# Prologue reordering: the first group's value projection moves to the f banks and runs ahead of the scores, with the three engine orders rearranged to match

A Trainium2 kernel in raw Bass, reviewed for correctness before it was run.

## The reference

~~~python
import numpy as np
import jax
import jax.numpy as jnp
def _softmax(x, axis=-1):
    return jax.nn.softmax(x, axis=axis)
def _gelu(x):
    return jax.nn.gelu(x, approximate=True)
def _silu(x):
    return jax.nn.silu(x)
def _sigmoid(x):
    return jax.nn.sigmoid(x)
def _layernorm(x, axis=-1, eps=1e-05):
    m = jnp.mean(x, axis=axis, keepdims=True)
    v = jnp.var(x, axis=axis, keepdims=True)
    return (x - m) / jnp.sqrt(v + eps)
def _scatter_add(tgt, idx, src, axis=0):
    return tgt.at[idx].add(src)
def _segment_sum(src, seg, n):
    return jax.ops.segment_sum(src, seg, n)
kernel_name = 'mk_seq_preln_d1_jaxref_r4_40e712'
def setup_inputs(seed: int=0):
    np.random.seed(seed)
    _w = jnp.asarray
    def _L0_attn_setup():
        import jax, jax.numpy as jnp
        import numpy as np
        B, N, D, F = (4, 1024, 256, 64)
        LN_EPS = 1e-05
        ATTN_EPS = 1e-06
        def _layer_norm(x, w, b):
            mu = jnp.mean(x, axis=-1, keepdims=True)
            var = jnp.var(x, axis=-1, keepdims=True)
            return (x - mu) * jax.lax.rsqrt(var + LN_EPS) * w + b
        def _linear(x, w, b):
            return jnp.einsum('bnd,fd->bnf', x, w) + b
        def _causal_linear_attn(Q, K, V, eps=ATTN_EPS):
            b, n, f = K.shape
            d = V.shape[-1]
            Qt = jnp.swapaxes(Q, 0, 1)
            Kt = jnp.swapaxes(K, 0, 1)
            Vt = jnp.swapaxes(V, 0, 1)
            def step(carry, qkv):
                KV, Ks = carry
                q, k, v = qkv
                KV = KV + k[:, :, None] * v[:, None, :]
                Ks = Ks + k
                num = jnp.einsum('bf,bfd->bd', q, KV)
                den = jnp.sum(q * Ks, axis=-1, keepdims=True) + eps
                return ((KV, Ks), num / den)
            init = (jnp.zeros((b, f, d), Q.dtype), jnp.zeros((b, f), Q.dtype))
            _, out = jax.lax.scan(step, init, (Qt, Kt, Vt))
            return jnp.swapaxes(out, 0, 1)
        key = jax.random.key(seed)
        ks = jax.random.split(key, 9)
        s = 0.02
        return {'x': jax.random.normal(ks[0], (B, N, D), dtype=jnp.float32), 'ln1_w': jnp.ones((D,), jnp.float32), 'ln1_b': jnp.zeros((D,), jnp.float32), 'q_w': jax.random.normal(ks[1], (F, D), jnp.float32) * s, 'q_b': jnp.zeros((F,), jnp.float32), 'k_w': jax.random.normal(ks[2], (F, D), jnp.float32) * s, 'k_b': jnp.zeros((F,), jnp.float32), 'v_w': jax.random.normal(ks[3], (D, D), jnp.float32) * s, 'v_b': jnp.zeros((D,), jnp.float32), 'o_w': jax.random.normal(ks[4], (D, D), jnp.float32) * s, 'o_b': jnp.zeros((D,), jnp.float32), 'ln2_w': jnp.ones((D,), jnp.float32), 'ln2_b': jnp.zeros((D,), jnp.float32), 'f1_w': jax.random.normal(ks[5], (4 * D, D), jnp.float32) * s, 'f1_b': jnp.zeros((4 * D,), jnp.float32), 'f2_w': jax.random.normal(ks[6], (D, 4 * D), jnp.float32) * s, 'f2_b': jnp.zeros((D,), jnp.float32)}
    _L0_attn_in = _L0_attn_setup()
    def _L0_ffn_setup():
        import jax, jax.numpy as jnp
        import numpy as np
        EPS = 1e-06
        LN_EPS = 1e-05
        def _absmean_core(W):
            gamma = jnp.mean(jnp.abs(W)) + EPS
            Ws = W / gamma
            Wq = jnp.sign(Ws) * jnp.minimum(jnp.round(jnp.abs(Ws)), 1.0)
            return (Wq, gamma)
        @jax.custom_vjp
        def absmean(W):
            return _absmean_core(W)[0]
        def _absmean_fwd(W):
            Wq, gamma = _absmean_core(W)
            return (Wq, gamma)
        def _absmean_bwd(gamma, g):
            return (g / gamma,)
        absmean.defvjp(_absmean_fwd, _absmean_bwd)
        def layernorm(x, w, b, eps=LN_EPS):
            mu = jnp.mean(x, axis=-1, keepdims=True)
            var = jnp.mean((x - mu) ** 2, axis=-1, keepdims=True)
            return (x - mu) * jax.lax.rsqrt(var + eps) * w + b
        key = jax.random.key(seed)
        k1, k2, k3 = jax.random.split(key, 3)
        d, h = (256, 1024)
        B, T = (8, 512)
        return {'x': jax.random.normal(k1, (B, T, d), jnp.float32), 'W_fc': jax.random.normal(k2, (h, d), jnp.float32), 'ln_w': jnp.ones((h,), jnp.float32), 'ln_b': jnp.zeros((h,), jnp.float32), 'W_proj': jax.random.normal(k3, (d, h), jnp.float32)}
    _L0_ffn_in = _L0_ffn_setup()
    _d = {'L0_attn_x': _L0_attn_in['x'], 'L0_attn_ln1_w': _L0_attn_in['ln1_w'], 'L0_attn_ln1_b': _L0_attn_in['ln1_b'], 'L0_attn_q_w': _L0_attn_in['q_w'], 'L0_attn_q_b': _L0_attn_in['q_b'], 'L0_attn_k_w': _L0_attn_in['k_w'], 'L0_attn_k_b': _L0_attn_in['k_b'], 'L0_attn_v_w': _L0_attn_in['v_w'], 'L0_attn_v_b': _L0_attn_in['v_b'], 'L0_attn_o_w': _L0_attn_in['o_w'], 'L0_attn_o_b': _L0_attn_in['o_b'], 'L0_attn_ln2_w': _L0_attn_in['ln2_w'], 'L0_attn_ln2_b': _L0_attn_in['ln2_b'], 'L0_attn_f1_w': _L0_attn_in['f1_w'], 'L0_attn_f1_b': _L0_attn_in['f1_b'], 'L0_attn_f2_w': _L0_attn_in['f2_w'], 'L0_attn_f2_b': _L0_attn_in['f2_b'], 'L0_ffn_W_fc': _L0_ffn_in['W_fc'], 'L0_ffn_ln_w': _L0_ffn_in['ln_w'], 'L0_ffn_ln_b': _L0_ffn_in['ln_b'], 'L0_ffn_W_proj': _L0_ffn_in['W_proj']}
    _x0 = _d['L0_attn_x']
    _d['L0_attn_x'] = jax.random.normal(jax.random.fold_in(jax.random.key(seed), 1), (8, 512, 256), dtype=_x0.dtype)
    del _x0
    return _d
def reference(L0_attn_x, L0_attn_ln1_w, L0_attn_ln1_b, L0_attn_q_w, L0_attn_q_b, L0_attn_k_w, L0_attn_k_b, L0_attn_v_w, L0_attn_v_b, L0_attn_o_w, L0_attn_o_b, L0_attn_ln2_w, L0_attn_ln2_b, L0_attn_f1_w, L0_attn_f1_b, L0_attn_f2_w, L0_attn_f2_b, L0_ffn_W_fc, L0_ffn_ln_w, L0_ffn_ln_b, L0_ffn_W_proj):
    def _L0_attn_ref(x, ln1_w, ln1_b, q_w, q_b, k_w, k_b, v_w, v_b, o_w, o_b, ln2_w, ln2_b, f1_w, f1_b, f2_w, f2_b):
        import jax, jax.numpy as jnp
        import numpy as np
        B, N, D, F = (4, 1024, 256, 64)
        LN_EPS = 1e-05
        ATTN_EPS = 1e-06
        def _layer_norm(x, w, b):
            mu = jnp.mean(x, axis=-1, keepdims=True)
            var = jnp.var(x, axis=-1, keepdims=True)
            return (x - mu) * jax.lax.rsqrt(var + LN_EPS) * w + b
        def _linear(x, w, b):
            return jnp.einsum('bnd,fd->bnf', x, w) + b
        def _causal_linear_attn(Q, K, V, eps=ATTN_EPS):
            b, n, f = K.shape
            d = V.shape[-1]
            Qt = jnp.swapaxes(Q, 0, 1)
            Kt = jnp.swapaxes(K, 0, 1)
            Vt = jnp.swapaxes(V, 0, 1)
            def step(carry, qkv):
                KV, Ks = carry
                q, k, v = qkv
                KV = KV + k[:, :, None] * v[:, None, :]
                Ks = Ks + k
                num = jnp.einsum('bf,bfd->bd', q, KV)
                den = jnp.sum(q * Ks, axis=-1, keepdims=True) + eps
                return ((KV, Ks), num / den)
            init = (jnp.zeros((b, f, d), Q.dtype), jnp.zeros((b, f), Q.dtype))
            _, out = jax.lax.scan(step, init, (Qt, Kt, Vt))
            return jnp.swapaxes(out, 0, 1)
        x_norm = _layer_norm(x, ln1_w, ln1_b)
        Q = jax.nn.elu(_linear(x_norm, q_w, q_b)) + 1.0
        K = jax.nn.elu(_linear(x_norm, k_w, k_b)) + 1.0
        V = _linear(x_norm, v_w, v_b)
        attn = _causal_linear_attn(Q, K, V)
        attn = _linear(attn, o_w, o_b)
        x = x + attn
        h = _layer_norm(x, ln2_w, ln2_b)
        h = jax.nn.gelu(_linear(h, f1_w, f1_b), approximate=False)
        x = x + _linear(h, f2_w, f2_b)
        return x
    def _L0_ffn_ref(x, W_fc, ln_w, ln_b, W_proj):
        import jax, jax.numpy as jnp
        import numpy as np
        EPS = 1e-06
        LN_EPS = 1e-05
        def _absmean_core(W):
            gamma = jnp.mean(jnp.abs(W)) + EPS
            Ws = W / gamma
            Wq = jnp.sign(Ws) * jnp.minimum(jnp.round(jnp.abs(Ws)), 1.0)
            return (Wq, gamma)
        @jax.custom_vjp
        def absmean(W):
            return _absmean_core(W)[0]
        def _absmean_fwd(W):
            Wq, gamma = _absmean_core(W)
            return (Wq, gamma)
        def _absmean_bwd(gamma, g):
            return (g / gamma,)
        absmean.defvjp(_absmean_fwd, _absmean_bwd)
        def layernorm(x, w, b, eps=LN_EPS):
            mu = jnp.mean(x, axis=-1, keepdims=True)
            var = jnp.mean((x - mu) ** 2, axis=-1, keepdims=True)
            return (x - mu) * jax.lax.rsqrt(var + eps) * w + b
        h = jnp.einsum('btd,hd->bth', x, absmean(W_fc))
        h = jax.nn.gelu(h, approximate=False)
        h = layernorm(h, ln_w, ln_b)
        return jnp.einsum('bth,dh->btd', h, absmean(W_proj))
    x = L0_attn_x
    x = x + _L0_attn_ref(_layernorm(x, axis=-1), L0_attn_ln1_w, L0_attn_ln1_b, L0_attn_q_w, L0_attn_q_b, L0_attn_k_w, L0_attn_k_b, L0_attn_v_w, L0_attn_v_b, L0_attn_o_w, L0_attn_o_b, L0_attn_ln2_w, L0_attn_ln2_b, L0_attn_f1_w, L0_attn_f1_b, L0_attn_f2_w, L0_attn_f2_b)
    x = x + _L0_ffn_ref(_layernorm(x, axis=-1), L0_ffn_W_fc, L0_ffn_ln_w, L0_ffn_ln_b, L0_ffn_W_proj)
    return x
_drawn_inputs = setup_inputs
def setup_inputs(seed=0):
    import zlib
    import numpy as np
    out = dict(_drawn_inputs(seed))
    spreads = {'L0_attn_ln1_w': (1.0, 0.6),
     'L0_attn_ln1_b': (0.0, 0.8),
     'L0_attn_q_b': (0.0, 0.8),
     'L0_attn_k_b': (0.0, 0.8),
     'L0_attn_v_b': (0.0, 0.478),
     'L0_attn_o_b': (0.0, 0.1),
     'L0_attn_ln2_w': (1.0, 0.6),
     'L0_attn_ln2_b': (0.0, 0.8),
     'L0_attn_f1_b': (0.0, 0.382),
     'L0_attn_f2_b': (0.0, 0.1),
     'L0_ffn_ln_w': (1.0, 0.2),
     'L0_ffn_ln_b': (0.0, 0.1)}
    factors = {'L0_attn_q_w': 8.0, 'L0_attn_k_w': 8.0, 'L0_attn_v_w': 6.111, 'L0_attn_o_w': 3.217}
    for name, (base, spread) in spreads.items():
        noise = np.random.default_rng([zlib.crc32(name.encode()), seed]).standard_normal(out[name].shape)
        drawn = base * np.exp(spread * noise) if base else spread * noise
        out[name] = jnp.asarray(drawn.astype(out[name].dtype))
    for name, factor in factors.items():
        out[name] = (out[name] * factor).astype(out[name].dtype)
    return out
~~~

## The kernel before

This version passed the check below.

Parts that the change does not touch are left out, as marked.

~~~python
from contextlib import ExitStack
import concourse.bass as bass
from concourse import mybir
F32 = mybir.dt.float32
F32R = mybir.dt.float32r
ALU = mybir.AluOpType
ACT = mybir.ActivationFunctionType
AXX = mybir.AxisListType.X
P = 128
LN_EPS = 1e-5
ATTN_EPS = 1e-6
ABSMEAN_EPS = 1e-6
RH = 8
RG = 3
def build(nc, x, wqk_d, wv_d, wo_d, f1_d, f2_d, fc_d, pj_d, vec_d, rows_d, out):
    G, N, D = x.shape
    FQ = 64
    T = N // P
    KD = D // P
    H = f1_d.shape[2]
    KH = H // P
    VW = D + 2
    NV = vec_d.shape[1]
    assert (T, KD, KH, NV) == (4, 2, 8, 35)
    def tiles(dram, g, h):
        return dram[g].rearrange("(t p) d -> p t d", p=P)[:, 2 * h:2 * h + 2, :]
    with ExitStack() as ctx:
        def sb(name, shape, dt=F32):
            return ctx.enter_context(nc.sbuf_tensor(name, shape, dt))
        def sem(name):
            return ctx.enter_context(nc.semaphore(name))
        bank = {n: ctx.enter_context(nc.psum_tensor("bank_" + n, [P, 512], F32))
                for n in ("f0", "f1", "y0", "y1", "p", "a0", "a1", "a2")}
        bank_f, bank_y, bank_a = [[bank[c + n] for n in "01"] for c in "fya"]
        bank_p, bank_q = bank["p"], bank["a2"]
        def by_k(b):
            return b[:].rearrange("p (k n) -> p k n", k=KD)
        wqk = [sb("wqk_hi", [P, KD, P], F32R), sb("wqk_lo", [P, KD, P], F32R)]
        wvo = [sb("wvo_hi", [P, KD, D], F32R), sb("wvo_lo", [P, KD, D], F32R)]
        wf1 = [sb("wf1_hi", [P, KD, H], F32R), sb("wf1_lo", [P, KD, H], F32R)]
        wf2 = sb("wf2", [P, KH, D])
        wfc = sb("wfc_t", [P, KD, H], F32R)
        wpj = sb("wpj_t", [P, KH, D], F32R)
        ident = sb("ident", [P, P])
        mean_w = sb("mean_w", [P, P])
        mask = sb("mask", [P, P])
        neg_half = sb("neg_half", [P, 8])
        fence = sb("fence", [P, 1])
        vec = sb("vec", [P, NV])
        ln1w_c, ln1b_c, ln2w_c, ln2b_c, vb_c = [vec[:, 2 * n:2 * n + 2] for n in range(5)]
        qkb_c, f1b_c, ln3w_c, ln3b_c = vec[:, 10:11], vec[:, 11:19], vec[:, 19:27], vec[:, 27:35]
        qk_bias = sb("qk_bias", [P, 1])
        f1_bias = sb("f1_bias", [P, KH])
        abs_sum = sb("abs_sum", [P, 4])
        abs_tot = sb("abs_tot", [P, 2])
        theta = sb("theta", [P, 4])
# ... lines 57 to 117 left out
        def _(sp):
# ... lines 119 to 136 left out
            sp.dma_start(fc_raw, fc_d).then_inc(s["fc_loaded"], 16)
            sp.wait_ge(s["wf1_lo"], 4)
            sp.wait_ge(s["f1b_done"], 1)
            sp.dma_start(pj_raw, pj_d).then_inc(s["pj_loaded"], 16)
# ... lines 141 to 149 left out
        def _(pe):
            def split3(ps, w, r, start, stop, skip=False):
                pe.matmul(ps, w[0], r[0], start=start, stop=False, skip_group_check=skip)
                pe.matmul(ps, w[0], r[1], start=False, stop=False, skip_group_check=skip)
                return pe.matmul(ps, w[1], r[0], start=False, stop=stop, skip_group_check=skip)
            def flip(b, src, h):
# ... lines 156 to 159 left out
                return mm
            def qkb():
                pe.wait_ge(s["wqk_loaded"], 16)
                pe.wait_ge(s["vec_loaded"], 16)
# ... lines 164 to 166 left out
                mm.then_inc(s["qkb_done"], 1)
            def wvo_mm():
                pe.wait_ge(s["wv_loaded"], 16)
                pe.wait_ge(s["wo_loaded"], 16)
# ... lines 171 to 174 left out
                mm.then_inc(s["wvo_done"], 1)
            def bvo():
                pe.wait_ge(s["wide_ready"], 4)
                pe.wait_ge(s["wvo_copied"], 1)
                for n, rhs in enumerate((wo_raw[:, 0, :], wo_raw[:, 1, :], wvo_raw[:, 0, :], wvo_raw[:, 1, :])):
                    mm = pe.matmul(bank_p[:, 0:D], wide[:, n, :], rhs, start=(n == 0), stop=(n == 3))
                mm.then_inc(s["bvo_done"], 1)
            def f1b():
                pe.wait_ge(s["f1_loaded"], 16)
                pe.wait_ge(s["vec_loaded"], 16)
# ... lines 185 to 189 left out
            def theta_sum():
                pe.wait_ge(s["abs_summed"], 4)
                pe.wait_ge(s["wvo_lo"], 2)
                pe.wait_ge(s["sums_w"], 2)
                pe.matmul(bank_y[1][:, 0:4], mean_w[:], abs_sum[:], start=True, stop=True).then_inc(s["theta_sum"], 1)
            def cpj():
                pe.wait_ge(s["tern"], 4)
                pe.wait_ge(s["ln3_hi"], 2)
                pe.wait_ge(s["ln3_lo"], 2)
                pe.wait_ge(s["bo_ready"], 1)
                pe.wait_ge(s["eps_raw_ready"], 1)
# ... lines 201 to 204 left out
            def spread():
# ... lines 206 to 210 left out
                mm.then_inc(s["spread_done"], 1)
            def tu(g, h):
                pe.wait_ge(s["u_ready"], 4 * g + 2 * h + 2)
                if g:
                    pe.wait_ge(s["z2_lo"], 2 * (g - 1) + h + 1)
                else:
                    pe.wait_ge(s["consts"], 2)
                flip(bank_a[h], u, h).then_inc(s["tu_done"], 1)
            def qk_mm(g):
                pe.wait_ge(s["u_lo"], 2 * g + 2)
                if g:
                    pe.wait_ge(s["xa_ready"], 4 * (g - 1) + 4)
                else:
                    pe.wait_ge(s["wqk_lo"], 2)
                for k in range(KD):
                    mm = split3(bank_q[:], [w[:, k, :] for w in wqk], [r[:, k, :] for r in uT],
                                k == 0, k == KD - 1)
                mm.then_inc(s["qk_done"], 1)
            def scores(g):
                pe.wait_ge(s["qk_lo"], 2 * g + 2)
                def block_of(ps, j, q0, q1):
                    pe.matmul(ps, k_stack[:, j * P:(j + 1) * P], q_stack[:, q0:q1], start=True, stop=False)
                    return pe.matmul(ps, k_lo[:, j * P:(j + 1) * P], q_stack[0:FQ, q0:q1], start=False, stop=True)
                for j in range(T):
                    mm = block_of(bank_q[:, j * P:(j + 1) * P], j, j * P, (j + 1) * P)
                mm.then_inc(s["s_done"], 1)
                block_of(bank_a[0][:, 0:3 * P], 0, P, N)
                block_of(bank_a[0][:, 3 * P:N], 2, 3 * P, N).then_inc(s["s_done"], 1)
                block_of(bank_a[1][:, 0:2 * P], 1, 2 * P, N).then_inc(s["s_done"], 1)
            def v_mm(g, h):
                pe.wait_ge(s["ae_lo" if h == 0 else "af_lo"], g + 1)
                if g == 0:
                    pe.wait_ge(s["wvo_lo"], 2)
                for j in range(2):
                    t = 2 * h + j
                    for k in range(KD):
                        mm = split3(bank_a[h][:, j * D:(j + 1) * D], [r[:, k, t * P:(t + 1) * P] for r in uT],
                                    [w[:, k, :] for w in wvo], k == 0, k == KD - 1)
                mm.then_inc(s["v_done"], 1)
            def attend(g, t):
                pe.wait_ge(s["v_lo"], 2 * g + t // 2 + 1)
                if t == 0:
                    pe.wait_ge(s["ad_lo"], g + 1)
                    if g == 0:
                        pe.wait_ge(s["eps_ready"], 1)
                        pe.wait_ge(s["rows_w"], 7)
                if t == 3:
                    pe.wait_ge(s["xa_ready"], 4 * g + 1)
                b = (bank_q, bank_a[0], bank_a[1], bank_q)[t]
                pe.matmul(b[:, 0:VW], ones_row[:], eps_row[:], start=True, stop=False)
                for j in range(t + 1):
                    if j == t:
                        w = [a[:, t * P:(t + 1) * P] for a in ad]
                    elif j == 1:
                        w = [a[:, (t - 2) * P:(t - 1) * P] for a in af]
                    else:
                        c = t - 1 if j == 0 else 3
                        w = [a[:, c * P:(c + 1) * P] for a in ae]
                    mm = split3(b[:, 0:VW], w, [r[:, j, :] for r in v], False, j == t)
                mm.then_inc(s["av_done"], 1)
            def tz2(g, h):
                pe.wait_ge(s["z2_ready"], 4 * g + 2 * h + 2)
                pe.wait_ge(s["xa_ready"], 4 * g + h + 2)
                flip(bank_a[h], z, h).then_inc(s["tz2_done"], 1)
            def f1(g, m):
                if m == 0:
                    pe.wait_ge(s["z2_lo"], 2 * g + 2)
                    if g == 0:
                        pe.wait_ge(s["wf1_lo"], 4)
                        pe.wait_ge(s["qk_bias_ready"], 1)
                if m >= 2:
                    pe.wait_ge(s["h_ready"], 8 * g + m - 1)
# ... lines 283 to 302 left out
            def tz3(g, h):
                pe.wait_ge(s["z3_ready"], 4 * g + 2 * h + 2)
                pe.wait_ge(s["h_ready"], 8 * g + 7 + h)
                flip(bank_f[h], z, h).then_inc(s["tz3_done"], 1)
            def fc(g, t, c):
                pe.wait_ge(s["z3_lo"], 2 * g + max(t // 2, c if t == 0 else 0) + 1)
                if t:
                    pe.wait_ge(s["h3_ready"], 8 * g + 2 * (t - 1) + c + 1)
# ... lines 311 to 328 left out
                mm.then_inc(s["tr_done"], 1)
            def proj(g, h, q):
                pe.wait_ge(s["g_lo"], 16 * g + 2 * (4 * h + q) + 2)
                if q == 0:
                    if g or h:
                        pe.wait_ge(s["out_ready"], 4 * g + 2 * h)
                    else:
                        pe.wait_ge(s["spread_ready"], 1)
                for i in range(2):
                    m = 2 * q + i
                    for t in range(2):
                        for part in range(2):
                            mm = pe.matmul(bank_p[:, t * D:(t + 1) * D],
                                           gr[part][:, (8 * g + 4 * h + q) % RG, i, t * P:(t + 1) * P], wpj[:, m, :],
                                           start=(m == 0 and t == 0 and part == 0), stop=(m == KH - 1 and part == 1),
                                           skip_group_check=True)
                mm.then_inc(s["pj_done"], 1)
            def first():
                qkb(); wvo_mm(); tu(0, 0); tu(0, 1); qk_mm(0); bvo(); f1b(); scores(0); v_mm(0, 0); v_mm(0, 1)
                attend(0, 0); attend(0, 1); attend(0, 2); attend(0, 3); tz2(0, 0); theta_sum(); tz2(0, 1); f1(0, 0)
                f1(0, 1); f1(0, 2); f1(0, 3); f2(0, 0); f2(0, 1); f2(0, 2); tu(1, 0); tu(1, 1); f1(0, 4); cpj()
                qk_mm(1); f2(0, 3); f1(0, 5); spread(); f1(0, 6); f2(0, 4); f2(0, 5); f1(0, 7); scores(1); f2(0, 6)
                f2(0, 7); v_mm(1, 0); v_mm(1, 1); attend(1, 0); attend(1, 1); tz3(0, 0); attend(1, 2); fc(0, 0, 0)
                tz3(0, 1); attend(1, 3); fc(0, 0, 1); fc(0, 1, 0); fc(0, 1, 1); tr(0, 0, 0); fc(0, 2, 0)
                tr(0, 0, 1); fc(0, 2, 1); tr(0, 0, 2); fc(0, 3, 0); proj(0, 0, 0); tr(0, 0, 3); tz2(1, 0)
                fc(0, 3, 1); proj(0, 0, 1); tz2(1, 1); tr(0, 1, 0); proj(0, 0, 2); proj(0, 0, 3)
            def step(g):
                f1(g, 0); tu(g + 1, 0); tr(g - 1, 1, 1); f1(g, 1); f1(g, 2); f1(g, 3); tr(g - 1, 1, 2)
                tr(g - 1, 1, 3); proj(g - 1, 1, 0); f1(g, 4); tu(g + 1, 1); f1(g, 5); f1(g, 6); qk_mm(g + 1)
                f2(g, 0); f2(g, 1); f2(g, 2); f2(g, 3); f2(g, 4); f2(g, 5); scores(g + 1); f1(g, 7); f2(g, 6)
                f2(g, 7); v_mm(g + 1, 0); v_mm(g + 1, 1); proj(g - 1, 1, 1); proj(g - 1, 1, 2); proj(g - 1, 1, 3)
                attend(g + 1, 0); tz3(g, 0); attend(g + 1, 1); tz3(g, 1); attend(g + 1, 2); fc(g, 0, 0); fc(g, 0, 1)
                fc(g, 1, 0); fc(g, 1, 1); attend(g + 1, 3); tr(g, 0, 0); fc(g, 2, 0); tr(g, 0, 1); fc(g, 2, 1)
                tr(g, 0, 2); proj(g, 0, 0); tr(g, 0, 3); tz2(g + 1, 0); fc(g, 3, 0); proj(g, 0, 1); fc(g, 3, 1)
                tz2(g + 1, 1); tr(g, 1, 0); proj(g, 0, 2); proj(g, 0, 3)
            def last():
                f1(6, 0); f1(6, 1); tr(5, 1, 1); tu(7, 0); f1(6, 2); tr(5, 1, 2); f1(6, 3); tu(7, 1); tr(5, 1, 3)
                f1(6, 4); proj(5, 1, 0); f1(6, 5); f1(6, 6); qk_mm(7); f1(6, 7); f2(6, 0); f2(6, 1); f2(6, 2)
                f2(6, 3); f2(6, 4); scores(7); f2(6, 5); f2(6, 6); f2(6, 7); v_mm(7, 0); v_mm(7, 1); proj(5, 1, 1)
                proj(5, 1, 2); proj(5, 1, 3); tz3(6, 0); attend(7, 0); attend(7, 1); attend(7, 2); tz3(6, 1)
                fc(6, 0, 0); attend(7, 3); fc(6, 0, 1); fc(6, 1, 0); fc(6, 1, 1); fc(6, 2, 0); tr(6, 0, 0)
# ... lines 370 to 383 left out
        def _(act):
# ... lines 385 to 390 left out
            def wvo_hi():
                act.wait_ge(s["wvo_done"], 1)
                act.wait_ge(s["vec_loaded"], 16)
                act.activation(wvo_raw.rearrange("p k d -> p (k d)"), bank_y[1][:], ACT.Copy).then_inc(s["wvo_copied"], 1)
                for k in range(KD):
                    act.activation(wvo[0][:, k, :], bank_y[1][:, k * D:(k + 1) * D], ACT.Copy,
                                   scale=ln1w_c[:, k:k + 1]).then_inc(s["wvo_hi"], 1)
            def eps_split():
                act.wait_ge(s["eps_raw_ready"], 1)
                act.wait_ge(s["rows_w"], 7)
                act.activation(eps_row[0:1, :], eps_raw[0:1, :], ACT.Copy).then_inc(s["eps_hi_ready"], 1)
                act.activation(eps_hi[32:33, :], eps_raw[32:33, :], ACT.Copy).then_inc(s["eps_hi_ready"], 1)
            def wf1_hi(n):
                k, half = n // 2, n % 2
                act.wait_ge(s["f1_loaded"], 16)
                act.wait_ge(s["vec_loaded"], 16)
                cols = slice(half * 512, (half + 1) * 512)
                act.activation(wf1[0][:, k, cols], f1_raw[:, k, cols], ACT.Copy,
                               scale=ln2w_c[:, k:k + 1]).then_inc(s["wf1_hi"], 1)
            def abs_part(n):
                raw = (fc_raw, pj_raw)[n // 2][:, n % 2, :]
                act.wait_ge(s[("fc_loaded", "pj_loaded")[n // 2]], 16)
# ... lines 413 to 415 left out
            def ln3_hi():
                act.wait_ge(s["vec_loaded"], 16)
                act.activation(ln3_split[:, :, 0], ln3w_c, ACT.Copy).then_inc(s["ln3_hi"], 1)
                act.activation(ln3_split[:, :, 1], ln3b_c, ACT.Copy).then_inc(s["ln3_hi"], 1)
            def rows():
                act.wait_ge(s["cpj_done"], 1)
                act.activation(pj_rows, bank_p[0:4, 0:D], ACT.Copy).then_inc(s["rows_ready"], 1)
            def spread_copy():
                act.wait_ge(s["spread_done"], 1)
                act.activation(pj_rows_b[:].rearrange("p r d -> p (r d)"), bank_p[:], ACT.Copy).then_inc(s["spread_ready"], 1)
            def normalise(dst, src, n, t, row, ready):
                bias, scale = [a[n][:, row, t:t + 1] if n == 0 else a[n][:, t:t + 1] for a in (sh, rs)]
                act.activation(dst[:, t, :], src[:, t, :], ACT.Identity, bias=bias, scale=scale).then_inc(s[ready], 1)
            def u_norm(g, h):
# ... lines 430 to 432 left out
                for t in (2 * h, 2 * h + 1):
                    normalise(u, x_sb, 0, t, 1, "u_ready")
            def n1(g):
                act.wait_ge(s["ln1_sh"], 2 * g + 2)
                if g:
# ... lines 438 to 441 left out
            def u_hi(g, h):
                act.wait_ge(s["tu_done"], 2 * g + h + 1)
                if g:
                    act.wait_ge(s["v_done"], 2 * (g - 1) + h + 1)
                act.activation(uT[0][:, :, 2 * h * P:(2 * h + 2) * P], by_k(bank_a[h]), ACT.Copy).then_inc(s["u_hi"], 1)
            def qk_exp(g):
                act.wait_ge(s["qk_relu_ready"], g + 1)
                act.activation(bank_q[:], bank_q[:], ACT.Exp, bias=qk_bias[:]).then_inc(s["qk_exp_ready"], 1)
            def qk_hi(g):
                act.wait_ge(s["qk_ready"], g + 1)
                if g:
                    act.wait_ge(s["s_done"], 3 * g)
                act.activation(q_stack[0:FQ, :], bank_q[0:FQ, :], ACT.Copy).then_inc(s["qk_hi"], 1)
                act.activation(k_stack[FQ:P, :], bank_q[FQ:P, :], ACT.Copy).then_inc(s["qk_hi"], 1)
                act.activation(k_stack[0:FQ, :], bank_q[FQ:P, :], ACT.Copy).then_inc(s["qk_hi"], 1)
            def ad_hi(g):
                act.wait_ge(s["ad_masked"], g + 1)
                if g:
                    act.wait_ge(s["av_done"], 4 * g)
                act.activation(ad[0][:], bank_q[:], ACT.Copy).then_inc(s["ad_hi"], 1)
            def ae_hi(g):
                act.wait_ge(s["s_done"], 3 * g + 2)
                if g:
                    act.wait_ge(s["av_done"], 4 * g)
                act.activation(ae[0][:], bank_a[0][:], ACT.Copy).then_inc(s["ae_hi"], 1)
            def af_hi(g):
                act.wait_ge(s["s_done"], 3 * g + 3)
                if g:
                    act.wait_ge(s["av_done"], 4 * g)
                act.activation(af[0][:], bank_a[1][:, 0:2 * P], ACT.Copy).then_inc(s["af_hi"], 1)
            def v_hi(g, h):
                act.wait_ge(s["v_done"], 2 * g + h + 1)
                if g:
                    act.wait_ge(s["av_done"], 4 * g)
                act.activation(v[0][:, 2 * h:2 * h + 2, 0:D], by_k(bank_a[h]), ACT.Copy).then_inc(s["v_hi"], 1)
            def z2_norm(g, h):
                act.wait_ge(s["ln2_sh"], 2 * g + h + 1)
                if g:
                    act.wait_ge(s["tz3_done"], 2 * (g - 1) + h + 1)
                for t in (2 * h, 2 * h + 1):
                    normalise(z, xa, 1, t, 0, "z2_ready")
            def z2_hi(g, h):
                act.wait_ge(s["tz2_done"], 2 * g + h + 1)
                if g:
                    act.wait_ge(s["f1_done"], 8 * g)
                act.activation(z2T[0][:, :, 2 * h * P:(2 * h + 2) * P], by_k(bank_a[h]), ACT.Copy).then_inc(s["z2_hi"], 1)
            def gelu(g, m):
                act.wait_ge(s["f1_done"], 8 * g + m + 1)
                if 8 * g + m >= RH:
                    act.wait_ge(s["f2_done"], 8 * g + m - RH + 1)
                elif m == 0:
                    act.wait_ge(s["f1_bias_ready"], 1)
                elif m == 5:
# ... lines 495 to 502 left out
            def z3_hi(g, h):
                act.wait_ge(s["tz3_done"], 2 * g + h + 1)
                if g:
                    act.wait_ge(s["fc_done"], 8 * (g - 1) + 4 * h + 4)
                act.activation(z3T[0][:, :, 2 * h * P:(2 * h + 2) * P], by_k(bank_f[h]), ACT.Copy).then_inc(s["z3_hi"], 1)
            def gelu3(g, t, c):
                act.wait_ge(s["fc_done"], 8 * g + 2 * t + c + 1)
                if g:
                    act.wait_ge(s["ln4_bn"], 8 * (g - 1) + 2 * t + c + 1)
                    act.wait_ge(s["tr_done"], 8 * (g - 1) + 4 * (t // 2) + 2 * c + 2)
                elif t == 0 and c == 0:
                    act.wait_ge(s["tern"], 4)
                act.activation(h3[:, t, c * 512:(c + 1) * 512], bank_f[c][:], ACT.Gelu).then_inc(s["h3_ready"], 1)
            def g_hi(g, h, q):
                n = 8 * g + 4 * h + q
                act.wait_ge(s["tr_done"], n + 1)
                if n >= RG:
                    act.wait_ge(s["pj_done"], n - RG + 1)
                for i in range(2):
                    m = 2 * q + i
                    act.activation(gr[0][:, n % RG, i, :], bank_y[q % 2][:, i * D:(i + 1) * D], ACT.Copy,
                                   scale=ln3w_c[:, m:m + 1]).then_inc(s["g_hi"], 1)
            def first():
                ln3_hi(); wqk_hi(); u_norm(0, 0); u_norm(0, 1); u_hi(0, 0); u_hi(0, 1); wvo_hi(); qk_exp(0)
                wf1_hi(0); qk_hi(0); wf1_hi(1); n1(0); ae_hi(0); af_hi(0); wf1_hi(2); wf1_hi(3); ad_hi(0)
                v_hi(0, 0); eps_split(); v_hi(0, 1); abs_part(0); abs_part(1); abs_part(2); abs_part(3)
                z2_norm(0, 0); z2_norm(0, 1); z2_hi(0, 0); z2_hi(0, 1); gelu(0, 0); gelu(0, 1); gelu(0, 2)
                u_norm(1, 0); gelu(0, 3); u_norm(1, 1); u_hi(1, 0); u_hi(1, 1); gelu(0, 4); rows(); n1(1); qk_exp(1)
                gelu(0, 5); qk_hi(1); spread_copy(); gelu(0, 6); gelu(0, 7); ae_hi(1); ad_hi(1); af_hi(1)
                v_hi(1, 0); v_hi(1, 1); z3_norm(0, 0); z3_hi(0, 0); z3_norm(0, 1); z3_hi(0, 1); gelu3(0, 0, 0)
                gelu3(0, 0, 1); gelu3(0, 1, 0); gelu3(0, 1, 1); g_hi(0, 0, 0); gelu3(0, 2, 0); g_hi(0, 0, 1)
                gelu3(0, 2, 1); z2_norm(1, 0); g_hi(0, 0, 2); gelu3(0, 3, 0); z2_norm(1, 1); z2_hi(1, 0)
                g_hi(0, 0, 3); z2_hi(1, 1); g_hi(0, 1, 0); u_norm(2, 0); gelu3(0, 3, 1)
            def step(g):
                u_norm(g + 1, 1); gelu(g, 0); gelu(g, 1); g_hi(g - 1, 1, 1); gelu(g, 2); g_hi(g - 1, 1, 2)
                gelu(g, 3); g_hi(g - 1, 1, 3); u_hi(g + 1, 0); gelu(g, 4); u_hi(g + 1, 1); qk_exp(g + 1); gelu(g, 5)
                qk_hi(g + 1); n1(g + 1); gelu(g, 6); ad_hi(g + 1); gelu(g, 7); af_hi(g + 1); ae_hi(g + 1)
                v_hi(g + 1, 0); v_hi(g + 1, 1); z3_norm(g, 0); z3_norm(g, 1); z3_hi(g, 0); z3_hi(g, 1)
                gelu3(g, 0, 0); gelu3(g, 0, 1); gelu3(g, 1, 0); gelu3(g, 1, 1); g_hi(g, 0, 0); gelu3(g, 2, 0)
                g_hi(g, 0, 1); z2_norm(g + 1, 0); gelu3(g, 2, 1); g_hi(g, 0, 2); z2_hi(g + 1, 0); z2_norm(g + 1, 1)
                gelu3(g, 3, 0); g_hi(g, 0, 3); gelu3(g, 3, 1); z2_hi(g + 1, 1); u_norm(g + 2, 0); g_hi(g, 1, 0)
            def last():
                gelu(6, 0); u_norm(7, 1); gelu(6, 1); u_hi(7, 0); g_hi(5, 1, 1); gelu(6, 2); u_hi(7, 1)
                g_hi(5, 1, 2); gelu(6, 3); gelu(6, 4); gelu(6, 5); g_hi(5, 1, 3); qk_exp(7); qk_hi(7); n1(7)
                gelu(6, 6); af_hi(7); gelu(6, 7); ae_hi(7); ad_hi(7); v_hi(7, 0); v_hi(7, 1); z3_norm(6, 0)
                z3_hi(6, 0); z3_norm(6, 1); z3_hi(6, 1); gelu3(6, 0, 0); gelu3(6, 0, 1); gelu3(6, 1, 0)
                z2_norm(7, 0); gelu3(6, 1, 1); gelu3(6, 2, 0); g_hi(6, 0, 0); g_hi(6, 0, 1); z2_norm(7, 1)
# ... lines 550 to 560 left out
        def _(dve):
# ... lines 562 to 576 left out
            def qk_bias_add():
                dve.wait_ge(s["qkb_done"], 1)
                dve.wait_ge(s["vec_loaded"], 16)
                dve.tensor_tensor(qk_bias[:], bank_f[0][:, 0:1], qkb_c, ALU.add).then_inc(s["qk_bias_ready"], 1)
            def wide_cols():
                dve.wait_ge(s["vec_loaded"], 16)
                dve.wait_ge(s["sums_w"], 2)
                for n, col in enumerate((vb_c[:, 0:1], vb_c[:, 1:2], ln1b_c[:, 0:1], ln1b_c[:, 1:2])):
                    dve.tensor_scalar(wide[:, n, :], mean_w[:], 0.0, col, ALU.mult, ALU.add).then_inc(s["wide_ready"], 1)
            def wvo_lo():
                dve.wait_ge(s["wvo_hi"], 2)
                for k in range(KD):
                    dve.scalar_tensor_tensor(wvo[1][:, k, :], bank_y[1][:, k * D:(k + 1) * D], ln1w_c[:, k:k + 1],
                                             wvo[0][:, k, :].bitcast(F32), ALU.mult, ALU.subtract).then_inc(s["wvo_lo"], 1)
            def bo_rows():
                dve.wait_ge(s["bvo_done"], 1)
                dve.tensor_scalar(eps_raw[:, 0:D], bank_p[0:33, 0:D], -ATTN_EPS, None, ALU.mult).then_inc(s["eps_raw_ready"], 1)
                dve.wait_ge(s["rows_loaded"], 16)
                dve.tensor_tensor(bo_b[:], bank_p[:, 0:D], ob_b, ALU.add).then_inc(s["bo_ready"], 1)
            def eps_lo():
                dve.wait_ge(s["eps_hi_ready"], 2)
                dve.tensor_tensor(eps_row[32:33, :], eps_raw[32:33, :], eps_hi[32:33, :].bitcast(F32),
                                  ALU.subtract).then_inc(s["eps_ready"], 1)
            def wf1_lo(n):
                k, half = n // 2, n % 2
                cols = slice(half * 512, (half + 1) * 512)
                dve.wait_ge(s["wf1_hi"], n + 1)
                dve.scalar_tensor_tensor(wf1[1][:, k, cols], f1_raw[:, k, cols], ln2w_c[:, k:k + 1],
                                         wf1[0][:, k, cols].bitcast(F32), ALU.mult, ALU.subtract).then_inc(s["wf1_lo"], 1)
            def f1_bias_add():
                dve.wait_ge(s["f1b_done"], 1)
                dve.tensor_tensor(f1_bias[:], bank_y[0][:, 0:KH], f1b_c, ALU.add).then_inc(s["f1_bias_ready"], 1)
# ... lines 609 to 617 left out
            def ternary(n):
# ... lines 619 to 626 left out
                dve.scalar_tensor_tensor(dst, raw, theta[:, w:w + 1], scratch, ALU.is_gt, ALU.subtract).then_inc(s["tern"], 1)
            def ln3_lo():
                dve.wait_ge(s["ln3_hi"], 2)
                for c, src in enumerate((ln3w_c, ln3b_c)):
                    dve.tensor_tensor(ln3_split[:, :, 2 + c], src, ln3_split[:, :, c].bitcast(F32),
                                      ALU.subtract).then_inc(s["ln3_lo"], 1)
            def selectors():
                dve.wait_ge(s["consts"], 2)
# ... lines 635 to 665 left out
            def ln1_shift(g):
                dve.wait_ge(s["ln1_rs"], g + 1)
                for row in (1, 0):
                    dve.scalar_tensor_tensor(sh[0][:, row, :], mv[0][:, :, 0], -1.0, rs[0][:, row, :],
                                             ALU.mult, ALU.mult).then_inc(s["ln1_sh"], 1)
            def lo_part(dst, b, hi, ready):
                dve.tensor_tensor(dst, b, hi.bitcast(F32), ALU.subtract).then_inc(s[ready], 1)
            def u_lo(g, h):
                dve.wait_ge(s["u_hi"], 2 * g + h + 1)
                cols = slice(2 * h * P, (2 * h + 2) * P)
                lo_part(uT[1][:, :, cols], by_k(bank_a[h]), uT[0][:, :, cols], "u_lo")
            def qk_max(g):
                dve.wait_ge(s["qk_done"], g + 1)
                if g == 0:
                    dve.wait_ge(s["qk_bias_ready"], 1)
                dve.tensor_scalar(qk_relu[:], bank_q[:], qk_bias[:], 0.0, ALU.add, ALU.max).then_inc(s["qk_relu_ready"], 1)
            def qk_sum(g):
                dve.wait_ge(s["qk_exp_ready"], g + 1)
                dve.scalar_tensor_tensor(bank_q[:], bank_q[:], 1.0, qk_relu[:], ALU.min, ALU.add).then_inc(s["qk_ready"], 1)
            def qk_lo(g):
                dve.wait_ge(s["qk_hi"], 3 * g + 3)
                lo_part(q_stack[FQ:P, :], bank_q[0:FQ, :], q_stack[0:FQ, :], "qk_lo")
                lo_part(k_lo[:], bank_q[FQ:P, :], k_stack[FQ:P, :], "qk_lo")
            def ad_mask(g):
                dve.wait_ge(s["s_done"], 3 * g + 1)
                if g == 0:
                    dve.wait_ge(s["consts"], 2)
                diag = bank_q[:].rearrange("p (j n) -> p j n", j=T)
                dve.tensor_tensor(diag, diag, mask[:].unsqueeze(1).to_broadcast([P, T, P]), ALU.mult).then_inc(s["ad_masked"], 1)
            def ad_lo(g):
                dve.wait_ge(s["ad_hi"], g + 1)
                lo_part(ad[1][:], bank_q[:], ad[0][:], "ad_lo")
            def ae_lo(g):
                dve.wait_ge(s["ae_hi"], g + 1)
                lo_part(ae[1][:], bank_a[0][:], ae[0][:], "ae_lo")
            def af_lo(g):
                dve.wait_ge(s["af_hi"], g + 1)
                lo_part(af[1][:], bank_a[1][:, 0:2 * P], af[0][:], "af_lo")
            def v_lo(g, h):
                dve.wait_ge(s["v_hi"], 2 * g + h + 1)
                lo_part(v[1][:, 2 * h:2 * h + 2, 0:D], by_k(bank_a[h]), v[0][:, 2 * h:2 * h + 2, 0:D], "v_lo")
            def attn_out(g, t):
                b = (bank_q, bank_a[0], bank_a[1], bank_q)[t]
                dve.wait_ge(s["av_done"], 4 * g + t + 1)
                dve.reciprocal(rden[:, t:t + 1], b[:, D:D + 1]).then_inc(s["rden_ready"], 1)
                dve.wait_ge(s["rden_ready"], 4 * g + t + 1)
                dve.wait_ge(s["n1o_ready"], 2 * g + t // 2 + 1)
                dve.scalar_tensor_tensor(xa[:, t, :], b[:, 0:D], rden[:, t:t + 1], xa[:, t, :],
                                         ALU.mult, ALU.add).then_inc(s["xa_ready"], 1)
            def ln2_stats(g, t):
                dve.wait_ge(s["xa_ready"], 4 * g + t + 1)
                dve.bn_stats(bn[1][:, t, :], xa[:, t, :]).then_inc(s["ln2_bn"], 1)
            def ln2_var(g, h):
                aggregate(1, (2 * h, 2 * h + 1), 4 * g + 2 * h + 2, 4 * g + 2 * h + 2)
                variance(1, g, h)
            def ln2_shift(g, h):
                shift(1, g, h)
            def z2_lo(g, h):
                dve.wait_ge(s["z2_hi"], 2 * g + h + 1)
# ... lines 725 to 755 left out
                    dve.scalar_tensor_tensor(yc[:, t, :], csum_b, sh[3][:, t:t + 1], yc[:, t, :],
                                             ALU.mult, ALU.add).then_inc(s["corrected"], 1)
            def g_lo(g, h, q):
                n = 8 * g + 4 * h + q
                dve.wait_ge(s["g_hi"], 2 * n + 2)
                for i in range(2):
                    m = 2 * q + i
                    dve.scalar_tensor_tensor(gr[1][:, n % RG, i, :], bank_y[q % 2][:, i * D:(i + 1) * D],
                                             ln3w_c[:, m:m + 1], gr[0][:, n % RG, i, :].bitcast(F32),
                                             ALU.mult, ALU.subtract).then_inc(s["g_lo"], 1)
            def output(g, h):
                dve.wait_ge(s["pj_done"], 8 * g + 4 * h + 4)
                for t in (2 * h, 2 * h + 1):
                    dve.wait_ge(s["corrected"], 4 * g + t + 1)
                    dve.scalar_tensor_tensor(yc[:, t, :], bank_p[:, (t % 2) * D:(t % 2 + 1) * D], rs[3][:, t:t + 1],
                                             yc[:, t, :], ALU.mult, ALU.add).then_inc(s["out_ready"], 1)
            def first():
                consts(); ln1_stats(0); wqk_lo(); qk_bias_add(); ln1_shift(0); u_lo(0, 0); u_lo(0, 1); wide_cols()
                wvo_lo(); qk_max(0); bo_rows(); ln3_lo(); qk_sum(0); wf1_lo(0); qk_lo(0); wf1_lo(1); ad_mask(0)
                ae_lo(0); af_lo(0); f1_bias_add(); wf1_lo(2); wf1_lo(3); ad_lo(0); v_lo(0, 0); eps_lo(); v_lo(0, 1)
                attn_out(0, 0); ln2_stats(0, 0); attn_out(0, 1); ln2_stats(0, 1); attn_out(0, 2); ln2_var(0, 0)
                ln2_stats(0, 2); attn_out(0, 3); ln2_stats(0, 3); ln2_var(0, 1); ln2_shift(0, 0); ln2_shift(0, 1)
                threshold(); z2_lo(0, 0); z2_lo(0, 1); ln1_stats(1); ternary(0); ln1_shift(1); ternary(1)
                ternary(2); selectors(); ternary(3); u_lo(1, 0); u_lo(1, 1); qk_max(1); qk_sum(1); qk_lo(1)
                ad_mask(1); ad_lo(1); ae_lo(1); af_lo(1); y_sum(0, 0); ln3_stats(0, 0); y_sum(0, 1); v_lo(1, 0)
                ln3_shift(0, 0); ln3_stats(0, 1); v_lo(1, 1); ln3_shift(0, 1); z3_lo(0, 0); attn_out(1, 0)
                ln2_stats(1, 0); attn_out(1, 1); ln2_stats(1, 1); z3_lo(0, 1); ln2_var(1, 0); attn_out(1, 2)
                ln2_stats(1, 2); ln4_stats(0, 0); ln2_shift(1, 0); attn_out(1, 3); ln2_stats(1, 3); g_lo(0, 0, 0)
                ln2_var(1, 1); g_lo(0, 0, 1); ln2_shift(1, 1); ln1_stats(2); g_lo(0, 0, 2); z2_lo(1, 0)
                g_lo(0, 0, 3); z2_lo(1, 1); ln1_shift(2); ln4_stats(0, 1); ln4_var(0, 0); g_lo(0, 1, 0)
            def step(g):
                correct(g - 1, 0); output(g - 1, 0); g_lo(g - 1, 1, 1); g_lo(g - 1, 1, 2); u_lo(g + 1, 0)
                ln4_stats(g - 1, 2); u_lo(g + 1, 1); g_lo(g - 1, 1, 3); ln4_stats(g - 1, 3); ln4_var(g - 1, 1)
                qk_max(g + 1); qk_sum(g + 1); qk_lo(g + 1); ad_mask(g + 1); correct(g - 1, 1); ae_lo(g + 1)
                ad_lo(g + 1); af_lo(g + 1); y_sum(g, 0); ln3_stats(g, 0); y_sum(g, 1); ln3_stats(g, 1)
                ln3_shift(g, 0); v_lo(g + 1, 0); ln3_shift(g, 1); output(g - 1, 1); v_lo(g + 1, 1); z3_lo(g, 0)
                attn_out(g + 1, 0); z3_lo(g, 1); ln2_stats(g + 1, 0); attn_out(g + 1, 1); attn_out(g + 1, 2)
                ln2_stats(g + 1, 1); ln4_stats(g, 0); ln2_stats(g + 1, 2); ln2_var(g + 1, 0); attn_out(g + 1, 3)
# ... lines 794 to 893 left out
_INS = ["L0_attn_x", "L0_attn_ln1_w", "L0_attn_ln1_b", "L0_attn_q_w", "L0_attn_q_b", "L0_attn_k_w", "L0_attn_k_b",
        "L0_attn_v_w", "L0_attn_v_b", "L0_attn_o_w", "L0_attn_o_b", "L0_attn_ln2_w", "L0_attn_ln2_b", "L0_attn_f1_w",
        "L0_attn_f1_b", "L0_attn_f2_w", "L0_attn_f2_b", "L0_ffn_W_fc", "L0_ffn_ln_w", "L0_ffn_ln_b", "L0_ffn_W_proj"]
def kernel(**inputs):
# ... lines 898 to 921 left out
    for name, a in laid.items():
        a = _np.ascontiguousarray(a)
        arrays[f"in_{name}"] = a
        args.append(nc.dram_tensor(f"in_{name}", a.shape, _mybir.dt.from_np(a.dtype), kind="ExternalInput").ap())
    args.append(nc.dram_tensor("out", x.shape, _mybir.dt.float32, kind="ExternalOutput").ap())
# ... lines 927 to 930 left out
~~~

## The change

In the first group the value projection had to wait until the score blocks in `bank_a[0]` and `bank_a[1]` were evacuated. The f banks are idle at that point, so `v_bank(g, h)` sends group 0's projection to `bank_f[h]`. `v_mm(0, h)` can then run while the q/k activation chain is still busy. The Tensor, Scalar and Vector `first()` lists are reordered so that the V split comes early, the diagonal scores come next, and `f1b` and the remaining weight preparation fill in behind.

~~~diff
--- before.py
+++ after.py
@@ -34,8 +34,10 @@
         bank_f, bank_y, bank_a = [[bank[c + n] for n in "01"] for c in "fya"]
         bank_p, bank_q = bank["p"], bank["a2"]
         def by_k(b):
             return b[:].rearrange("p (k n) -> p k n", k=KD)
+        def v_bank(g, h):
+            return bank_a[h] if g else bank_f[h]
         wqk = [sb("wqk_hi", [P, KD, P], F32R), sb("wqk_lo", [P, KD, P], F32R)]
         wvo = [sb("wvo_hi", [P, KD, D], F32R), sb("wvo_lo", [P, KD, D], F32R)]
         wf1 = [sb("wf1_hi", [P, KD, H], F32R), sb("wf1_lo", [P, KD, H], F32R)]
         wf2 = sb("wf2", [P, KH, D])
@@ -237,15 +239,17 @@
                 block_of(bank_a[0][:, 0:3 * P], 0, P, N)
                 block_of(bank_a[0][:, 3 * P:N], 2, 3 * P, N).then_inc(s["s_done"], 1)
                 block_of(bank_a[1][:, 0:2 * P], 1, 2 * P, N).then_inc(s["s_done"], 1)
             def v_mm(g, h):
-                pe.wait_ge(s["ae_lo" if h == 0 else "af_lo"], g + 1)
-                if g == 0:
+                if g:
+                    pe.wait_ge(s["ae_lo" if h == 0 else "af_lo"], g + 1)
+                else:
                     pe.wait_ge(s["wvo_lo"], 2)
+                    pe.wait_ge(s["qk_bias_ready"], 1)
                 for j in range(2):
                     t = 2 * h + j
                     for k in range(KD):
-                        mm = split3(bank_a[h][:, j * D:(j + 1) * D], [r[:, k, t * P:(t + 1) * P] for r in uT],
+                        mm = split3(v_bank(g, h)[:, j * D:(j + 1) * D], [r[:, k, t * P:(t + 1) * P] for r in uT],
                                     [w[:, k, :] for w in wvo], k == 0, k == KD - 1)
                 mm.then_inc(s["v_done"], 1)
             def attend(g, t):
                 pe.wait_ge(s["v_lo"], 2 * g + t // 2 + 1)
@@ -343,9 +347,9 @@
                                            start=(m == 0 and t == 0 and part == 0), stop=(m == KH - 1 and part == 1),
                                            skip_group_check=True)
                 mm.then_inc(s["pj_done"], 1)
             def first():
-                qkb(); wvo_mm(); tu(0, 0); tu(0, 1); qk_mm(0); bvo(); f1b(); scores(0); v_mm(0, 0); v_mm(0, 1)
+                qkb(); wvo_mm(); tu(0, 0); tu(0, 1); qk_mm(0); bvo(); v_mm(0, 0); v_mm(0, 1); scores(0); f1b()
                 attend(0, 0); attend(0, 1); attend(0, 2); attend(0, 3); tz2(0, 0); theta_sum(); tz2(0, 1); f1(0, 0)
                 f1(0, 1); f1(0, 2); f1(0, 3); f2(0, 0); f2(0, 1); f2(0, 2); tu(1, 0); tu(1, 1); f1(0, 4); cpj()
                 qk_mm(1); f2(0, 3); f1(0, 5); spread(); f1(0, 6); f2(0, 4); f2(0, 5); f1(0, 7); scores(1); f2(0, 6)
                 f2(0, 7); v_mm(1, 0); v_mm(1, 1); attend(1, 0); attend(1, 1); tz3(0, 0); attend(1, 2); fc(0, 0, 0)
@@ -472,9 +476,9 @@
             def v_hi(g, h):
                 act.wait_ge(s["v_done"], 2 * g + h + 1)
                 if g:
                     act.wait_ge(s["av_done"], 4 * g)
-                act.activation(v[0][:, 2 * h:2 * h + 2, 0:D], by_k(bank_a[h]), ACT.Copy).then_inc(s["v_hi"], 1)
+                act.activation(v[0][:, 2 * h:2 * h + 2, 0:D], by_k(v_bank(g, h)), ACT.Copy).then_inc(s["v_hi"], 1)
             def z2_norm(g, h):
                 act.wait_ge(s["ln2_sh"], 2 * g + h + 1)
                 if g:
                     act.wait_ge(s["tz3_done"], 2 * (g - 1) + h + 1)
@@ -523,10 +527,10 @@
                     act.activation(gr[0][:, n % RG, i, :], bank_y[q % 2][:, i * D:(i + 1) * D], ACT.Copy,
                                    scale=ln3w_c[:, m:m + 1]).then_inc(s["g_hi"], 1)
             def first():
                 ln3_hi(); wqk_hi(); u_norm(0, 0); u_norm(0, 1); u_hi(0, 0); u_hi(0, 1); wvo_hi(); qk_exp(0)
-                wf1_hi(0); qk_hi(0); wf1_hi(1); n1(0); ae_hi(0); af_hi(0); wf1_hi(2); wf1_hi(3); ad_hi(0)
-                v_hi(0, 0); eps_split(); v_hi(0, 1); abs_part(0); abs_part(1); abs_part(2); abs_part(3)
+                wf1_hi(0); qk_hi(0); v_hi(0, 0); v_hi(0, 1); n1(0); eps_split(); wf1_hi(1); ad_hi(0)
+                ae_hi(0); af_hi(0); wf1_hi(2); wf1_hi(3); abs_part(0); abs_part(1); abs_part(2); abs_part(3)
                 z2_norm(0, 0); z2_norm(0, 1); z2_hi(0, 0); z2_hi(0, 1); gelu(0, 0); gelu(0, 1); gelu(0, 2)
                 u_norm(1, 0); gelu(0, 3); u_norm(1, 1); u_hi(1, 0); u_hi(1, 1); gelu(0, 4); rows(); n1(1); qk_exp(1)
                 gelu(0, 5); qk_hi(1); spread_copy(); gelu(0, 6); gelu(0, 7); ae_hi(1); ad_hi(1); af_hi(1)
                 v_hi(1, 0); v_hi(1, 1); z3_norm(0, 0); z3_hi(0, 0); z3_norm(0, 1); z3_hi(0, 1); gelu3(0, 0, 0)
@@ -702,9 +706,9 @@
                 dve.wait_ge(s["af_hi"], g + 1)
                 lo_part(af[1][:], bank_a[1][:, 0:2 * P], af[0][:], "af_lo")
             def v_lo(g, h):
                 dve.wait_ge(s["v_hi"], 2 * g + h + 1)
-                lo_part(v[1][:, 2 * h:2 * h + 2, 0:D], by_k(bank_a[h]), v[0][:, 2 * h:2 * h + 2, 0:D], "v_lo")
+                lo_part(v[1][:, 2 * h:2 * h + 2, 0:D], by_k(v_bank(g, h)), v[0][:, 2 * h:2 * h + 2, 0:D], "v_lo")
             def attn_out(g, t):
                 b = (bank_q, bank_a[0], bank_a[1], bank_q)[t]
                 dve.wait_ge(s["av_done"], 4 * g + t + 1)
                 dve.reciprocal(rden[:, t:t + 1], b[:, D:D + 1]).then_inc(s["rden_ready"], 1)
@@ -770,10 +774,10 @@
                     dve.scalar_tensor_tensor(yc[:, t, :], bank_p[:, (t % 2) * D:(t % 2 + 1) * D], rs[3][:, t:t + 1],
                                              yc[:, t, :], ALU.mult, ALU.add).then_inc(s["out_ready"], 1)
             def first():
                 consts(); ln1_stats(0); wqk_lo(); qk_bias_add(); ln1_shift(0); u_lo(0, 0); u_lo(0, 1); wide_cols()
-                wvo_lo(); qk_max(0); bo_rows(); ln3_lo(); qk_sum(0); wf1_lo(0); qk_lo(0); wf1_lo(1); ad_mask(0)
-                ae_lo(0); af_lo(0); f1_bias_add(); wf1_lo(2); wf1_lo(3); ad_lo(0); v_lo(0, 0); eps_lo(); v_lo(0, 1)
+                wvo_lo(); qk_max(0); bo_rows(); ln3_lo(); qk_sum(0); wf1_lo(0); qk_lo(0); v_lo(0, 0); v_lo(0, 1); eps_lo(); ad_mask(0)
+                wf1_lo(1); ad_lo(0); ae_lo(0); af_lo(0); wf1_lo(2); wf1_lo(3); f1_bias_add()
                 attn_out(0, 0); ln2_stats(0, 0); attn_out(0, 1); ln2_stats(0, 1); attn_out(0, 2); ln2_var(0, 0)
                 ln2_stats(0, 2); attn_out(0, 3); ln2_stats(0, 3); ln2_var(0, 1); ln2_shift(0, 0); ln2_shift(0, 1)
                 threshold(); z2_lo(0, 0); z2_lo(0, 1); ln1_stats(1); ternary(0); ln1_shift(1); ternary(1)
                 ternary(2); selectors(); ternary(3); u_lo(1, 0); u_lo(1, 1); qk_max(1); qk_sum(1); qk_lo(1)
~~~

## The check

The check is the build for the chip, then a run in the instruction-level simulator with its race detector on. The run must end, and the outputs must be finite and agree with the reference within bounds. The ways it can end:

A. it passes
B. a data race: two accesses to the same memory (SBUF, PSUM or DRAM) that nothing orders, a PSUM bank conflict among them
C. a semaphore race: a wait that different increments can meet, or an increment or clear that is not ordered with a wait and can change what the wait sees
D. deadlock or hang: instructions wait on each other for ever, whether the build finds the cycle, the simulator stops, or the run times out
E. NaN or inf turns up in an output or on the way
F. wrong values: finite, but they differ from the reference by more than the check allows
G. a read of memory that was never written or still holds another tile's data, or an access out of bounds
H. the build refuses the kernel: no space, an operand or instruction that the hardware rules do not allow, or a check of the builder such as low-precision accumulation
I. the chip stops the program with an error

## The review, before the run

**New use of bank_f, group 0.** `qkb` leaves its result in `bank_f[0][:, 0:1]`, and `qk_bias_add` reads it. `v_mm(0, h)` now waits on `qk_bias_ready` >= 1, so that overwrite is ordered. It also waits on `wvo_lo` >= 2. Its operand `uT` is covered by `u_lo` >= 2 in `qk_mm(0)`, earlier on the same engine. The next writer is `f1(0, m)`. PE has by then passed `v_lo` >= 2 in `attend(0, 2)`, and `v_lo` itself follows `v_hi`. Safe.

**Scores.** `scores(0)` overwrites `bank_a[0]` and `bank_a[1]` after `u_lo` >= 2. It overwrites `bank_q` after `qk_lo` >= 2, which implies `qk_hi` >= 3. Safe.

**Deadlock.** The three new lists were walked together.
- `v_hi(0, *)` needs only `v_mm`, which PE runs before it blocks in `scores(0)`.
- `eps_lo` needs `eps_split`, which ACT runs before `ad_hi`.
- `ad_mask` needs `s_done` >= 1, and `wf1_lo(1)` needs `wf1_hi(1)`, which precedes `ad_hi`.
- `f1_bias_add` needs `f1b`, which PE runs before `attend`.
- `pj_raw` needs `wf1_lo` >= 4 and `f1b_done`; neither depends on `abs_part`.

No cycle was found. Increment totals are unchanged, so waits in later groups keep their values.

**Least trusted place: what `attend(0, 1)` and `attend(0, 2)` stand on.** These read `ae` and `af` as weights and write `bank_a[0]` and `bank_a[1]`:
- t = 1 writes `bank_a[0][:, 0:VW]` and reads columns 0:P of both `ae` parts.
- t = 2 writes `bank_a[1][:, 0:VW]` and reads `ae` columns P:2P and `af` columns 0:P.

`attend` never waits on `ae_lo` or `af_lo`. Its waits are `v_lo`, then at t = 0 `ad_lo`, `eps_ready` and `rows_w`, and at t = 3 `xa_ready`.

Before the change the protection came from `v_mm`: `pe.wait_ge(s["ae_lo" if h == 0 else "af_lo"], g + 1)` ran on PE for every group. The edit keeps that line only under `if g:`. For group 0 nothing on PE waits for either semaphore.

The new orders give no indirect cover:
- DVE runs `ad_lo(0); ae_lo(0); af_lo(0)`, so `ad_lo` >= 1 is reached before `ae_lo` starts.
- ACT runs `ad_hi(0)`, then `ae_hi(0); af_hi(0)`. Through `ad_lo`, PE learns only that `ad_hi` finished.
- `v_lo` >= 2 and `eps_ready` come earlier still on DVE.
- The shown waits of `f1b`, which sits between `scores(0)` and `attend(0, 0)`, are on loads only.
- `xa_ready` at t = 3 does come after `af_lo`, but that is two blocks too late.

So the opening matmul of `attend(0, 1)`, `pe.matmul(b[:, 0:VW], ones_row[:], eps_row[:], start=True, stop=False)`, writes `bank_a[0]` with no order against `ae_hi` and `ae_lo`, which read that bank. Its weight reads are likewise unordered against the ACT and DVE writes of `ae`. `attend(0, 2)` repeats this with `bank_a[1]` and `af`.

The window is real. After `ad_lo`, DVE still has a 512-column PSUM subtraction for `ae_lo`, while PE has only four matmuls in `attend(0, 0)`. The Trainium skill's PSUM page says the hardware does not arbitrate between engines on one bank and quadrant, so a semaphore must do it.

If the detector missed this, `ae[1]` could be read before its first write, or the bank could be overwritten before its split, giving wrong values. The ordering fault is reached first.

**Other points.** In later groups `v_bank` returns `bank_a[h]` with the old wait, so they are unchanged. Shapes agree: `by_k(v_bank(g, h))` is a 512-column view in both cases. Dtypes and numerics are unchanged.

Chances: A 4%, B 86%, C 1%, D 2%, E 1%, F 2%, G 3%, H 1%, I 0%.

Forecast: B

## The result

The version failed with a data race.

~~~text
PsumBankConflict: PSUM bank conflict (core 0): PE WRITE(bank_a0) and the earlier Activation READ(bank_a0) both use PSUM bank 5, partitions 0-31, and nothing orders them: the earlier instruction is Activation instruction #29 and engine PE is only synchronized with Activation instructions through #28. Two engines may not access one 2048-byte PSUM bank within the same 32-partition quadrant at the same time, reads included and whether or not their bytes overlap (here partitions 0-127 on Activation and 0-127 on PE): the bank is one single-ported RAM per partition and the hardware does not arbitrate. On trn2 the NEFF runs to completion and NRT reports TRAINIUM_NC_ERROR_TYPE_PSUM_COLLISION (NRT_EXEC_COMPLETED_WITH_ERR, code 1004), a colliding read can return corrupted data and a colliding Activation or DVE write is mostly dropped; measured for every pairing of a PE write, an Activation read or write and a DVE read or write in one block, clean across quadrants and across banks. Order the two with a semaphore wait, or put them on different banks. (neuron-cc's scheduler fences such pairs, in a pass concourse does not run; Tile serializes the accesses to each PSUM bank.)
Prior Instruction I-3378 : ACT Activation wait:S[s_done]>=2 out=[dt.float32r@ae_hi_set:[[512, 128], [1, 512]]] in=[dt.float32@bank_a0_set:[[512, 128], [1, 512]], 0, 1, 0] func=ActivationFunctionType.Copy  update:S[ae_hi]++1
Current Instruction I-242 :  PE Matmult wait:S[v_lo]>=1 out=[dt.float32@bank_a0_set:[[512, 128], [1, 258]]] in=[dt.float32r@eps_row_set:[[258, 33], [1, 258]], dt.float32r@ones_row_set:[[128, 33], [1, 128]]] start_tensor_calc=True stop_tensor_calc=False tile_size=(64, 128) tile_position=(0, 0) 
~~~

## The repair

A later version passed the same check. Against the failing version:

~~~diff
--- before.py
+++ after.py
@@ -252,18 +252,20 @@
                                     [w[:, k, :] for w in wvo], k == 0, k == KD - 1)
                 mm.then_inc(s["v_done"], 1)
             def attend(g, t):
                 pe.wait_ge(s["v_lo"], 2 * g + t // 2 + 1)
                 if t == 0:
                     pe.wait_ge(s["ad_lo"], g + 1)
                     if g == 0:
                         pe.wait_ge(s["eps_ready"], 1)
                         pe.wait_ge(s["rows_w"], 7)
+                if g == 0 and t in (1, 2):
+                    pe.wait_ge(s[("ae_lo", "af_lo")[t - 1]], 1)
                 if t == 3:
                     pe.wait_ge(s["xa_ready"], 4 * g + 1)
                 b = (bank_q, bank_a[0], bank_a[1], bank_q)[t]
                 pe.matmul(b[:, 0:VW], ones_row[:], eps_row[:], start=True, stop=False)
                 for j in range(t + 1):
                     if j == t:
                         w = [a[:, t * P:(t + 1) * P] for a in ad]
                     elif j == 1:
                         w = [a[:, (t - 2) * P:(t - 1) * P] for a in af]
~~~

## Why

**The fault.** Two accesses to `bank_a[0]` lost their order when the wait in `v_mm` became conditional and the Vector list was reordered. The old line `pe.wait_ge(s["ae_lo" if h == 0 else "af_lo"], g + 1)` did two jobs in every group:
- it protected `bank_a[h]` from the write of `v_mm` itself;
- it told PE, before any `attend`, that the `ae` and `af` splits were finished and had left their banks.

For group 0 the projection moved to `bank_f[h]`, so the first job disappeared. The second remained, because `attend(0, 1)` and `attend(0, 2)` still write `bank_a[0]` and `bank_a[1]` and read `ae` and `af`. The change put the wait under `if g:` and placed nothing in `attend` for it.

The Vector order had been a second cover. Before the change it ran `ae_lo(0); af_lo(0)` ahead of `ad_lo(0)` and `v_lo(0, 0)`, and `attend` waits on those last two. The new order runs `v_lo(0, 0); v_lo(0, 1); eps_lo(); ad_mask(0)`, then `wf1_lo(1); ad_lo(0); ae_lo(0); af_lo(0)`. Every wait that PE makes before `attend(0, 1)` can therefore be met while the `ae` split is unfinished.

**The message.** The current instruction waits `S[v_lo]>=1` and writes `bank_a0`. The formula `2 * g + t // 2 + 1` gives 1 only for g = 0 with t = 0 or 1, and t = 1 selects `bank_a[0]`. With `eps_row` and `ones_row` as operands, it is the opening matmul of `attend(0, 1)`.

The prior instruction waits `s_done>=2` and writes `ae_hi`. The formula `3 * g + 2` gives 2 for g = 0, so it is `ae_hi(0)`. PE is synchronized with Activation only through #28, and `ae_hi(0)` is #29. In ACT's list the one-instruction `ad_hi(0)` stands directly before it, which agrees with PE learning of ACT's progress through `ad_lo`.

**The repair.** It adds two lines to `attend`:

`if g == 0 and t in (1, 2):`
`pe.wait_ge(s[("ae_lo", "af_lo")[t - 1]], 1)`

At t = 1 PE waits for `ae_lo`, which itself waits for `ae_hi`. That orders both engines' reads of `bank_a[0]` before the matmul, and both writes of `ae` before the weight reads. At t = 2 the `af_lo` wait does the same for `bank_a[1]` and `af`. `attend(0, 3)` reads both sets and is covered, because PE has already passed both waits.

This is a cure, since the waits name the producers of the data and the last readers of the banks. It adds no cycle: `scores(0)` precedes `attend` on PE, and DVE runs both splits before `attn_out(0, 0)`.

The repair leaves `v_bank`, the `qk_bias_ready` wait, the place of `f1b()` and all three reordered lists as they were. It passed, so none of those had to change, although the reordered Vector list is what removed the second cover.

**Not settled.** The tool names only one conflict. The matching conflict on `bank_a[1]`, the conflict with `ae_lo`'s read and the unordered reads of `ae` and `af` follow from the code, but no run shows them. A repair with only one of the two waits, or one that puts `ae_lo(0); af_lo(0)` back before `ad_lo(0)`, was not run.

## On a chip

Yes, it could do harm: the Trainium skill's PSUM page says the hardware does not arbitrate two engines on one bank and quadrant, so an overlap raises `PSUM_COLLISION` and the colliding read of `bank_a[0]` by `ae_hi` or `ae_lo` can return wrong data. The code adds a second harm, since `attend(0, 1)` could take `ae` as weights before the split is written. Nothing shown tells whether the two accesses would overlap in time on a real run.

## The review in hindsight

The review was right in letter and place. The deciding step was to ask what the wait in `v_mm` had protected besides `v_mm`'s own output, and then to list what `attend` waits on: "For group 0 nothing on PE waits for either semaphore." It then tested indirect cover through the new Vector and Scalar orders and found that PE learns only that `ad_hi` finished, which agrees with the message's "through #28". It also named the exact matmul, the one reading `ones_row` and `eps_row`.

One omission is real. "Before the change the protection came from `v_mm`" credits a single guard. The old Vector list also ran `ae_lo(0); af_lo(0)` before `ad_lo(0)`, and `attend(0, 0)` waits on `ad_lo`, so order was covered twice. The reordering of the list removed the second cover and shares the cause.

The sentence "The window is real" rests on a rough count of work, and no run shows the overlap in time. The forecast did not depend on it.

## What to carry to other kernels

When a wait is dropped because its own instruction moved to another buffer, list every later instruction that relied on the same wait, on that engine or through it, and check that some remaining wait still orders each. When an engine's list is reordered, recheck each semaphore that used to imply an earlier step: here `ad_lo` covered `ae_lo` and `af_lo` only while it came after them. In PSUM, check order by bank and quadrant and count reads as well, because a matmul that reuses a bank must follow every engine's last read of it.
